# A change to a kernel

A Trainium2 kernel in raw Bass. Each change is traced through the code before it is run; then its result is given, and at the end why.

## The inputs

From the reference program:

~~~python
kernel_name = 'mk_recurrent_d4_jaxref_r8_7c1c13'
~~~

The reference program's inputs, by name, type and shape:

~~~text
L0_attn_x: float32 [16, 256, 128]
L0_attn_Wq: float32 [128, 128]
L0_attn_bq: float32 [128]
L0_attn_Wk: float32 [128, 128]
L0_attn_bk: float32 [128]
L0_attn_Wv: float32 [128, 128]
L0_attn_bv: float32 [128]
L0_attn_Wo: float32 [128, 128]
L0_attn_bo: float32 [128]
L0_attn_relpos_table: float32 [64, 128]
L0_attn_ln_gamma: float32 [128]
L0_attn_ln_beta: float32 [128]
L0_attn_Wrk: float32 [128, 128]
L0_attn_brk: float32 [128]
L0_attn_Wrq: float32 [128, 128]
L0_attn_brq: float32 [128]
L0_ffn_W_exp: float32 [128, 512]
L0_ffn_b_exp: float32 [512]
L0_ffn_up_weights: float32 [9, 256, 2, 2]
L0_ffn_up_bias: float32 [512]
L0_ffn_down_weights: float32 [9, 256, 2, 2]
L0_ffn_W_con: float32 [512, 128]
L0_ffn_b_con: float32 [128]
L0_ffn_down_bias: float32 [128]
L1_attn_W_q: float32 [128, 128]
L1_attn_W_k: float32 [128, 128]
L1_attn_W_v: float32 [128, 128]
L1_ffn_slot_init: float32 [64, 128]
L1_ffn_w1: float32 [256, 64]
L1_ffn_b1: float32 [64]
L1_ffn_w2: float32 [64, 64]
L1_ffn_b2: float32 [64]
L1_ffn_tau: float32 [1]
L1_ffn_Wih: float32 [384, 128]
L1_ffn_Whh: float32 [384, 128]
L1_ffn_bih: float32 [384]
L1_ffn_bhh: float32 [384]
L1_ffn_wq: float32 [128, 32]
L1_ffn_bq: float32 [32]
L1_ffn_wk: float32 [128, 32]
L1_ffn_bk: float32 [32]
L1_ffn_wv: float32 [128, 128]
L1_ffn_bv: float32 [128]
L1_ffn_ln_g: float32 [128]
L1_ffn_ln_b: float32 [128]
L1_ffn_wvp: float32 [128, 128]
L1_ffn_bvp: float32 [128]
L1_ffn_wo: float32 [128, 128]
L1_ffn_bo: float32 [128]
L2_attn_qkv: float32 [128, 3, 16, 64]
L2_attn_out_w: float32 [16, 64, 128]
L2_attn_rpe_bias: float32 [16, 256]
L2_ffn_wq: float32 [128, 128]
L2_ffn_wk: float32 [128, 128]
L2_ffn_wv: float32 [128, 128]
L2_ffn_wp: float32 [128, 128]
L2_ffn_wo: float32 [128, 128]
L2_ffn_ln1_g: float32 [128]
L2_ffn_ln1_b: float32 [128]
L2_ffn_ln2_g: float32 [128]
L2_ffn_ln2_b: float32 [128]
L2_ffn_sel_w: float32 [128, 32]
L2_ffn_keys: float32 [32, 128, 128]
L2_ffn_values: float32 [32, 128, 128]
L3_attn_ln_g: float32 [128]
L3_attn_ln_b: float32 [128]
L3_attn_f_in_w: float32 [512, 128]
L3_attn_f_conv_w: float32 [256, 4]
L3_attn_f_conv_b: float32 [256]
L3_attn_f_xproj_w: float32 [96, 256]
L3_attn_f_dt_w: float32 [256, 64]
L3_attn_f_dt_b: float32 [256]
L3_attn_f_Alog: float32 [256, 16]
L3_attn_f_D: float32 [256]
L3_attn_f_out_w: float32 [128, 256]
L3_attn_b_in_w: float32 [512, 128]
L3_attn_b_conv_w: float32 [256, 4]
L3_attn_b_conv_b: float32 [256]
L3_attn_b_xproj_w: float32 [96, 256]
L3_attn_b_dt_w: float32 [256, 64]
L3_attn_b_dt_b: float32 [256]
L3_attn_b_Alog: float32 [256, 16]
L3_attn_b_D: float32 [256]
L3_attn_b_out_w: float32 [128, 256]
L3_ffn_router_w: float32 [128, 16]
L3_ffn_router_b: float32 [16]
L3_ffn_w_gate: float32 [16, 128, 176]
L3_ffn_w_up: float32 [16, 128, 176]
L3_ffn_w_down: float32 [16, 176, 128]
L3_ffn_sw_gate: float32 [128, 176]
L3_ffn_sw_up: float32 [128, 176]
L3_ffn_sw_down: float32 [176, 128]
~~~

## The kernel

This version passes the check below. Parts that the changes do not touch are left out, as marked.

~~~python
from contextlib import ExitStack
import numpy as np
import concourse.bass as bass
from concourse import mybir
F32 = mybir.dt.float32
U32 = mybir.dt.uint32
BF16 = mybir.dt.bfloat16
ALU = mybir.AluOpType
ACT = mybir.ActivationFunctionType
AX_X = mybir.AxisListType.X
P = 128
T = 256
NB = 16
H = 16
BANK = 512
LN_EPS = 1e-5
MASKED = -1e30
class Scope:
    def __init__(self, nc, name):
        self.nc, self.name, self.ctx, self.nums = nc, f"{name}_{nc.next_id()}", ExitStack(), []
    def __enter__(self):
        return self
    def __exit__(self, *e):
        self.ctx.__exit__(*e)
        self.nc.reset_free_semaphores(sorted(self.nc.free_semaphores))
    def sb(self, name, shape, dt=F32):
        return self.ctx.enter_context(self.nc.sbuf_tensor(f"{self.name}_{name}", shape, dt))
    def banks(self, name, n=1):
        return self.ctx.enter_context(self.nc.psum_tensor(f"{self.name}_{name}_psum", [P, n, BANK], F32))
    def sems(self, names):
        got = [self.ctx.enter_context(self.nc.semaphore(f"{self.name}_{n}")) for n in names.split()]
        self.nums += [s.num for s in got]
        return got[0] if len(got) == 1 else got
    def barrier(self):
        lo, hi = min(self.nums), max(self.nums)
        assert hi - lo + 1 == len(self.nums), self.nums
        self.nc.all_engine_barrier(sems_to_clear=range(lo, hi + 1))
class Link:
    def __init__(self, engine, sem):
        self.engine, self.sem, self.n = engine, sem, 0
    def __call__(self, ins):
        self.n += 1
        ins.then_inc(self.sem, 1)
        self.engine.wait_ge(self.sem, self.n)
def make_constants(nc, scope):
    c = {
        "mean": scope.sb("mean", [P, P]), "center": scope.sb("center", [P, P]), "ones": scope.sb("ones", [P, P]), "ident": scope.sb("ident", [P, P]),
        "earlier": scope.sb("earlier", [P, P]), "eps": scope.sb("eps", [P, 1]), "eps_twice": scope.sb("eps_twice", [P, 1]),
    }
    with Scope(nc, "const") as s:
        filled = s.sems("filled")
        with nc.Block() as block:
            @block.gpsimd
            def _(pool):
                nc.gpsimd.memset(c["mean"][:], 1.0 / P)
                nc.gpsimd.memset(c["center"][:], -1.0 / P)
                nc.gpsimd.memset(c["ones"][:], 1.0)
                nc.gpsimd.memset(c["eps"][:], LN_EPS)
                nc.gpsimd.memset(c["eps_twice"][:], LN_EPS * LN_EPS)
                nc.gpsimd.memset(c["ident"][:], 0.0)
                nc.gpsimd.memset(c["earlier"][:], 1.0).then_inc(filled, 1)
                pool.wait_ge(filled, 1)
                nc.gpsimd.affine_select(out=c["ident"][:], in_=c["ident"][:], compare_op=ALU.not_equal, fill=1.0,
                                        base=0, pattern=[[-1, P]], channel_multiplier=1)
                nc.gpsimd.affine_select(out=c["center"][:], in_=c["center"][:], compare_op=ALU.not_equal, fill=1.0 - 1.0 / P,
                                        base=0, pattern=[[-1, P]], channel_multiplier=1)
                nc.gpsimd.affine_select(out=c["earlier"][:], in_=c["earlier"][:], compare_op=ALU.is_gt, fill=0.0,
                                        base=0, pattern=[[1, P]], channel_multiplier=-1).then_inc(filled, 1)
        s.barrier()
    return c
def column(v):
    return v.rearrange("(c p) -> p c", p=min(P, v.shape[0]))
def gate_and_norm(nc, c, x, xn, s=None, g=None, gate=False, norm=True, out=None, affine=None, again=None, loads=(), ahead=(), beside=None):
# ... lines 74 to 80 stand in the diff
            rs = q.sb("inv_dev", [P, N, W])
            cen = q.banks("centered", NC)
            var = beside["var"] if beside and "var" in beside else q.banks("var", NV)
# ... lines 84 to 90 stand in the diff
        def also(place, engine):
            if beside and place in beside:
# ... lines 93 to 98 stand in the diff
            @block.scalar
            def _(act):
                def square(k):
                    act.wait_ge(centered, k + 1)
                    if k >= NBUF:
                        act.wait_ge(var_ready, k - NBUF + 1)
                    nc.scalar.activation(sq[:, k % NBUF, :], cen[:, k % NC, :], ACT.Square).then_inc(squared, 1)
                def take_log(k):
                    act.wait_ge(var_ready, k + 1)
                    ins = nc.scalar.activation(rs[:, k, :], var[:, k % NV, :], ACT.Ln, bias=c["eps"][:])
                    if again is not None:
                        ins = nc.scalar.activation(rs2[:, k, :], var[:, k % NV, :], ACT.Ln, bias=c["eps_twice"][:],
                                                   scale=1.0 + LN_EPS)
                    ins.then_inc(logged, 1)
                def root(k):
                    act.wait_ge(logged, k + 1)
                    ins = nc.scalar.activation(rs[:, k, :], rs[:, k, :], ACT.Exp, scale=-0.5)
                    if again is not None:
                        ins = nc.scalar.activation(rs2[:, k, :], rs2[:, k, :], ACT.Exp, scale=-0.5)
                    ins.then_inc(rooted, 1)
                if gate:
# ... lines 120 to 133 stand in the diff
                if gate:
                    for k in range(N):
                        if on_pool(k):
                            pool.wait_ge(gated, k + 1)
                            nc.gpsimd.tensor_tensor(g[:, cols(k)], g[:, cols(k)], s[:, cols(k)], ALU.mult).then_inc(mixed_pool, 1)
# ... lines 139 to 144 stand in the diff
                    dve.wait_ge(gated, k + 1)
                    nc.vector.tensor_tensor(g[:, cols(k)], g[:, cols(k)], s[:, cols(k)], ALU.mult).then_inc(mixed_dve, 1)
# ... lines 147 to 164 stand in the diff
                    for k in range(N):
# ... lines 166 to 171 stand in the diff
                        dve.wait_ge(landed, 16 * len(loads))
                    for k in range(N + 1):
                        if k < N:
                            scale(k)
                        if k >= 1:
                            shift(k - 1)
                also("vector_last", dve)
            if norm:
                @block.tensor
                def _(pe):
                    def center(k):
# ... lines 183 to 189 stand in the diff
                        pe.wait_ge(squared, k + 1)
                        if k >= NV:
# ... lines 192 to 203 stand in the diff
                            pe.wait_ge(normed, k + 1)
                            beside["tensor"](pe, k, *own)
            @block.sync
            def _(sp):
                also("sync_first", sp)
                for dst, src in loads:
                    sp.dma_start(dst, src, allow_slow_non_contiguous=True).then_inc(landed, 16)
                for dst, src in ahead:
                    sp.dma_start(dst, src, allow_slow_non_contiguous=True).then_inc(ahead_in, 16)
                also("sync", sp)
                if out is not None:
                    for k in range(N):
                        sp.wait_ge(x_new, k + 1)
                        sp.dma_start(out[:, cols(k)], x[:, cols(k)]).then_inc(stored, 16)
                    sp.wait_ge(stored, 16 * N)
                if loads:
                    sp.wait_ge(landed, 16 * len(loads))
                if ahead:
                    sp.wait_ge(ahead_in, 16 * len(ahead))
        q.barrier()
class Butterfly:
    F, ST = 512, 9
    def __init__(self, scope, d):
        F = self.F
        self.d = d
        self.up, self.up_bias = scope.sb("up", [P, 2, F]), scope.sb("up_bias", [1, 2, F])
        self.down = scope.sb("down", [P, 2, F])
        self.w = scope.sb("stage_w", [P, 2, 2 * F])
        self.tmp, self.bias_tmp = scope.sb("tmp", [P, F]), scope.sb("bias_tmp", [1, F])
        self.bias_up = scope.sb("bias_up", [P, F // P])
        self.bias_out = scope.sb("bias_out", [P, 2])
        self.ops = []
        for h in range(2 * self.ST):
            i, k = h // 2, h % 2
            for n in range(6):
                for what in ("down",) if k else ("up", "up_bias"):
                    self.ops.append((h, what, self.ST - 1 - i if k else i, i, n))
    def first_of(self, h):
        return sum(1 for op in self.ops if op[0] < h)
    def loads(self):
        d = self.d
        return [(self.up[:, 0, :], d["W_exp"]), (self.down[:, 0, :], d["W_conT"]),
                (self.up_bias[:, 0, :], d["b_exp"].rearrange("(a n) -> a n", a=1)), (self.bias_up[:], column(d["up_bias"])),
                (self.bias_out[:, 0:1], column(d["b_con"])), (self.bias_out[:, 1:2], column(d["down_bias"]))]
    def weights(self, h):
        i, k = h // 2, h % 2
        src = self.d["down_weights"][self.ST - 1 - i] if k else self.d["up_weights"][i]
        return self.w[:, h % 2, :], src.rearrange("k r c -> (k r c)").unsqueeze(0).broadcast_to([P, 2 * self.F])
    def turn(self, eng, op):
        h, what, st, i, n = op
        rows = 1 if what == "up_bias" else P
        both = {"up": self.up, "up_bias": self.up_bias, "down": self.down}[what]
        size, nb = 2 ** st, self.F // (2 * 2 ** st)
        def split(t):
            return t.rearrange("p (m r n) -> p m r n", r=2, n=size)
        y, o = split(both[0:rows, i % 2, :]), split(both[0:rows, 1 - i % 2, :])
        m = split(self.tmp[0:rows, :]) if what != "up_bias" else split(self.bias_tmp[:])
        w = self.w[0:rows, h % 2, :].rearrange("p (m n r c) -> p m n r c", m=nb, n=size, r=2, c=2)
        r = n // 3
        def weight(cc):
            return w[:, :, :, cc, r] if what == "down" else w[:, :, :, r, cc]
        if n % 3 == 0:
            return eng.tensor_tensor(m[:, :, r, :], weight(1), y[:, :, 1, :], ALU.mult)
        if n % 3 == 1:
            return eng.tensor_tensor(o[:, :, r, :], weight(0), y[:, :, 0, :], ALU.mult)
        return eng.tensor_tensor(o[:, :, r, :], o[:, :, r, :], m[:, :, r, :], ALU.add)
def l0_attention(nc, c, d, tables, x, x_home, xn, s_out, scratch):
    WIN, HD, NG = 64, 8, 4
    NK = 3 * P
    SC = 1.0 / float(np.sqrt(HD * 3.0))
    NSEQ = xn.shape[1] // T
    NQ = NSEQ * NG
    LAST = NG * (NSEQ + 1)
    TOK = H * WIN
    with Scope(nc, "a0") as s:
        wq, wk, wv, wo = (s.sb(n, [P, P]) for n in ("Wq", "Wk", "Wv", "Wo"))
        vec = s.sb("vectors", [P, 8])
        pick, mask = s.sb("pick_head", [H, P]), s.sb("mask", [P, NG])
        shift_q, shift_k, shift_m = s.sb("shift_q", [P, 1]), s.sb("shift_k", [P, 1]), s.sb("shift_q_masked", [P, NG])
        rb = {"k": s.sb("rk_blocks", [P, 8, WIN]), "q": s.sb("rq_blocks", [P, 8, WIN])}
# ... lines 284 to 286 left out
        with Scope(nc, "a0t") as t:
# ... lines 288 to 293 left out
            step, filled, lower, selected, table, rel_in, rest_in, mm, root, x_in = t.sems(
                "step filled lower selected table rel_in rest_in mm root x_in")
            names = ["bv", "bo", "ln_gamma", "ln_beta", "bq", "bk", "brk", "brq"]
            with nc.Block() as block:
# ... lines 298 to 336 left out
                def _(act):
                    act.wait_ge(mm, 2)
                    nc.scalar.activation(rel2[:], pj[:, 1, 0:WIN], ACT.Sqrt, bias=c["eps"][:]).then_inc(root, 1)
                @block.vector
                def _(dve):
# ... lines 342 to 351 left out
                    dve.wait_ge(root, 1)
# ... lines 353 to 368 left out
        gate_and_norm(nc, c, x, xn, ahead=tables.loads() + [tables.weights(0), tables.weights(1)])
# ... lines 370 to 381 left out
        (qk_mm, v_mm, st_mm, bc_mm, y_mm, band_mm, logit_mm, tr_mm, pv_mm, qk_kept, v_kept, lo_kept, hi_kept, st_sb, o_ready,
         y_kept, q_masked, zeroed, masked, key_cut, logits, probs, pt_dve, pt_act, o_kept, inv_ok, turned_op, weight_in0, weight_in1,
         *ins_) = s.sems(
# ... lines 385 to 407 left out
        with nc.Block() as block:
            @block.tensor
            def _(pe):
# ... lines 411 to 436 left out
                def bands(n, p):
# ... lines 438 to 441 left out
                    if p is None:
# ... lines 443 to 473 left out
                def transpose(k, g):
                    pe.wait_ge(probs, 8 * k + 2 * g + 2)
                    if g == 0:
                        n = band_of(k)
                        pe.wait_ge(lo_kept, 4 * NSEQ if n is None else n + 1)
                    elif g == 1:
                        n = band_of(k)
                        pe.wait_ge(hi_kept, 4 * NSEQ if n is None else n + 1)
                        if n is None:
# ... lines 483 to 487 left out
                    if g == 0 and band_of(k) is None:
# ... lines 489 to 514 left out
                for p in range(LAST + 1):
# ... lines 516 to 528 left out
                    if band_of(p) is not None:
                        bands(band_of(p), p)
            @block.scalar
            def _(act):
                def keep(what, b):
                    if what == "qk":
                        act.wait_ge(qk_mm, b + 1)
                        if b:
                            act.wait_ge(band_mm, 4 * b)
                            act.wait_ge(q_masked, 5 * b)
                        nc.scalar.activation(kB[:], pj[:, 0, T:2 * T], ACT.Identity, bias=vec[:, 5:6]).then_inc(qk_kept, 1)
                        nc.scalar.activation(qB[:], pj[:, 0, 0:T], ACT.Identity, bias=vec[:, 4:5]).then_inc(qk_kept, 1)
                    elif what == "v":
                        act.wait_ge(v_mm, b + 1)
                        if b >= 2:
                            act.wait_ge(pv_mm, NG * (b - 1))
                        nc.scalar.activation(v[:, b % 2, :, :].rearrange("p a (j e) -> p a j e", e=40)[:, :, :, 0:HD],
                                             pj[:, 0, 0:T].rearrange("p (a j e) -> p a j e", a=8, j=NG),
                                             ACT.Copy).then_inc(v_kept, 1)
                    elif what == "y":
                        act.wait_ge(y_mm, b + 1)
                        nc.scalar.activation(s_out[:, toks(b)], pj[:, 0, 0:T], ACT.Identity, bias=vec[:, 1:2]).then_inc(y_kept, 1)
# ... lines 551 to 576 left out
                keep("qk", 0)
                for n in range(4):
                    keep_band(n)
                keep("v", 0)
                keep("qk", 1)
                for n in range(4, 6):
                    keep_band(n)
                for p in range(LAST + 1):
                    if p % NG == 2 and 0 <= p // NG - 1 < NSEQ:
                        keep_o(p // NG - 1)
                    for what, b in first(p):
                        keep(what, b)
# ... lines 589 to 595 left out
                    for what, b in second(p):
                        keep(what, b)
                    if p < NQ:
                        exps(p, 3)
                    if band_of(p) is not None:
                        keep_band(band_of(p))
            @block.vector
            def _(dve):
                def keep(what, b):
                    if what == "st":
                        dve.wait_ge(st_mm, b + 1)
                        if b:
                            dve.wait_ge(bc_mm, b)
                        nc.vector.tensor_copy(sums_t[:], pj[0:H, 0, 0:T]).then_inc(st_sb, 1)
                    elif what == "bc":
                        dve.wait_ge(bc_mm, b + 1)
                        dve.wait_ge(o_kept, b + 1)
                        if b:
                            dve.wait_ge(y_mm, b)
                        nc.vector.tensor_tensor(o_norm[:], pj[:, 0, 0:T], o_raw[:], ALU.mult).then_inc(o_ready, 1)
# ... lines 616 to 639 left out
                def turn_table():
                    n, op = next(ops, (None, None))
                    if op is None:
# ... lines 643 to 651 left out
                for p in range(LAST + 1):
                    if p % NG == 1 and 0 <= p // NG - 1 < NSEQ:
                        invert(p // NG - 1)
                    for what, b in first(p):
                        keep(what, b)
# ... lines 657 to 665 left out
                    if band_of(p) is not None:
                        keep_band(band_of(p))
            @block.sync
            def _(sp):
# ... lines 670 to 709 left out
                def write_and_load(n):
                    write(n)
                    while due[0] is not None and (tables.first_of(due[0] - 1) - 1) // 3 <= n - 6:
# ... lines 713 to 726 left out
                assert due[0] is None
            @block.gpsimd
            def _(pool):
                def mask_bands(b, j):
                    def keep(slab, start, n, base, sign, fill):
                        part = slab[:, j, :, start:start + n]
                        return nc.gpsimd.affine_select(out=part, in_=part, compare_op=ALU.is_ge, fill=fill, base=base,
                                                       pattern=[[0, 4], [-sign, n]], channel_multiplier=sign)
                    pool.wait_ge(key_in[j], 64 * (b + 1))
                    keep(B, 64, P, -1, 1, 0.0)
                    keep(B, 256, 64, -1, 1, 0.0).then_inc(key_cut, 1)
                    pool.wait_ge(query_in[j], 64 * (b + 1))
                    keep(A, 0, 64, 63, -1, 0.0)
                    keep(A, P + 64, P, -1, -1, 0.0).then_inc(zeroed, 1)
                    pool.wait_ge(zeroed, NG * b + j + 1)
                    keep(A, 0, P, 0, 1, MASKED)
                    keep(A, 2 * P, P, 0, 1, MASKED).then_inc(masked, 1)
# ... lines 744 to 761 left out
def l0_ffn(nc, c, tables, xn, g_out):
# ... lines 763 to 765 left out
    with Scope(nc, "f0m") as s:
# ... lines 767 to 769 left out
        W = BANK
# ... lines 771 to 775 left out
        made, turned, kept, biased, up_mm, acted, y_mm, y_out = s.sems("made turned kept biased up_mm acted y_mm y_out")
        with nc.Block() as block:
            @block.tensor
            def _(pe):
# ... lines 780 to 800 left out
                pe.wait_ge(kept, 2)
# ... lines 802 to 806 left out
            def _(act):
                act.wait_ge(kept, 1)
# ... lines 809 to 816 left out
            def _(dve):
# ... lines 818 to 820 left out
                nc.vector.tensor_tensor(bias_up[:], bias_up[:], tp[:, 1, 0:NF], ALU.add).then_inc(kept, 1)
                dve.wait_ge(turned, NF)
                nc.vector.tensor_copy(down[:].rearrange("p c n -> p (c n)"), tp[:, 0, :]).then_inc(kept, 1)
# ... lines 824 to 828 left out
def l2_attention(nc, c, d, vec, loads, ahead, beside, x, xn, s_out, g):
# ... lines 830 to 835 left out
    with Scope(nc, "a2") as s:
# ... lines 837 to 843 left out
        with Scope(nc, "a2t") as t:
# ... lines 845 to 867 left out
            gate_and_norm(nc, c, x, xn, s_out, g, gate=True, again=(g, vec[:, 0:1], vec[:, 1:2]), loads=loads, ahead=ahead,
                          beside={"sems": "rpe_in zeroed padded summed ready rows_out bias_in " + beside["sems"],
# ... lines 870 to 881 left out
        (proj_mm, qk_kept, v_kept, y_kept, logit_mm, logits, probs, inv, scaled, tr_mm, pt_kept, pv_mm, o_kept) = s.sems(
            "proj_mm qk_kept v_kept y_kept logit_mm logits probs inv scaled tr_mm pt_kept pv_mm o_kept")
# ... lines 884 to 903 left out
        made = {u: sum(1 for w in uses[:n + 1] if w[0] != "t") for n, u in enumerate(uses)}
        def toks(b):
            return slice(b * T, (b + 1) * T)
        with nc.Block() as block:
            @block.tensor
            def _(pe):
# ... lines 910 to 945 left out
                def transpose(u):
                    h = 4 * u[1] + u[2]
                    pe.wait_ge(scaled, h + 1)
# ... lines 949 to 980 left out
            def _(act):
                def keep(u):
                    i = u[2]
                    act.wait_ge(proj_mm, made[u])
                    dst = (qT, kT)[i % 2][:, 2 * (i // 2):2 * (i // 2) + 2, :].rearrange("p j t -> p (j t)")
                    nc.scalar.activation(dst, tb[:, place[u] % NB3, :], ACT.Copy).then_inc(qk_kept, 1)
# ... lines 987 to 1003 left out
                for u in first:
                    if u[0] == "qk":
                        keep(u)
                for p in range(NS + 2):
# ... lines 1008 to 1014 left out
                    for u in todo[0:1]:
                        keep(u)
                    if p < NS:
                        exps(p, 2)
                    for u in todo[1:2]:
                        keep(u)
# ... lines 1021 to 1023 left out
            def _(dve):
                def keep(u):
                    what, b, i = u
                    src = tb[:, place[u] % NB3, :]
                    dve.wait_ge(proj_mm, made[u])
                    if what == "v":
                        if b >= 2:
                            dve.wait_ge(pv_mm, ND * (b - 1))
                        nc.vector.tensor_copy(v[:, b % 2, i // 2, (i % 2) * BANK:(i % 2 + 1) * BANK], src).then_inc(v_kept, 1)
                    else:
                        nc.vector.tensor_copy(s_out[:, toks(b)], src[:, 0:T]).then_inc(y_kept, 1)
# ... lines 1035 to 1054 left out
                for u in first:
                    if u[0] == "v":
                        keep(u)
                for p in range(NS + 2):
                    mine = [u for u in beside(p) if u[0] != "qk"]
                    def take(some):
                        for u in some:
                            if u[0] == "t":
                                turn(p - 1, u[2])
                            else:
                                keep(u)
# ... lines 1066 to 1080 left out
            def _(pool):
                for p in range(NS):
                    for i in range(4):
# ... lines 1084 to 1089 left out
                        ins.then_inc(scaled, 1)
# ... lines 1091 to 1096 left out
    both = [np.concatenate(v, 0) for v in ((co, co), (si, -si), (si, co))]
    assert both[0].shape == (2 * half, n)
    return np.stack(both, 1).astype(np.float32)
def relative_attention(nc, c, tables, src, xa, out):
# ... lines 1101 to 1104 left out
    with Scope(nc, "r2") as s:
# ... lines 1106 to 1119 left out
        (qk_mm, v_mm, st_mm, bc_mm, y_mm, z_mm, logit_mm, tr_mm, pv_mm, q_sb, v_sb, probs, pt_lo, pt_hi, o_sb, k_sb, maxed, m_ready,
         inv_ok, st_sb, o_ready, y_out, q_masked, g_ready) = s.sems(
# ... lines 1122 to 1131 left out
        with nc.Block() as block:
# ... lines 1133 to 1256 left out
            def _(act):
                def keep(what, b):
                    if what == "qk":
                        act.wait_ge(qk_mm, b + 1)
                        if b:
                            act.wait_ge(q_masked, NG * b)
                        nc.scalar.activation(qs[:], zb[:, 0, 0:T], ACT.Copy, scale=float(HD) ** -0.5).then_inc(q_sb, 1)
                    elif what == "v":
                        act.wait_ge(v_mm, b + 1)
                        if b >= 2:
                            act.wait_ge(pv_mm, NG * (b - 1))
                        nc.scalar.activation(v[:, b % 2, :, :].rearrange("p a (j e) -> p a j e", e=40)[:, :, :, 0:HD],
                                             zb[:, 1, 0:T].rearrange("p (a j e) -> p a j e", a=8, j=NG),
                                             ACT.Copy).then_inc(v_sb, 1)
# ... lines 1271 to 1292 left out
                keep("qk", 0)
                keep("v", 0)
                for p in range(LAST + 1):
# ... lines 1296 to 1302 left out
                    for what, b in beside(p):
                        keep(what, b)
# ... lines 1305 to 1336 left out
            def _(dve):
                def keep(what, b):
                    if what == "qk":
                        dve.wait_ge(qk_mm, b + 1)
                        if b >= 2:
                            dve.wait_ge(logit_mm, 4 * NG * (b - 1))
                        nc.vector.tensor_copy(kc[:, b % 2, :], zb[:, 1, 0:T]).then_inc(k_sb, 1)
                    elif what == "st":
                        dve.wait_ge(st_mm, b + 1)
                        if b:
                            dve.wait_ge(bc_mm, b)
                        nc.vector.tensor_copy(sums_t[:], zb[0:H, 0, 0:T]).then_inc(st_sb, 1)
                    elif what == "bc":
                        dve.wait_ge(bc_mm, b + 1)
                        dve.wait_ge(o_sb, b + 1)
                        if b:
                            dve.wait_ge(y_mm, b)
                        nc.vector.tensor_tensor(o_norm[:], zb[:, 0, 0:T], o_raw[:], ALU.mult).then_inc(o_ready, 1)
                    elif what == "y":
                        dve.wait_ge(y_mm, b + 1)
                        nc.vector.tensor_tensor(out[:, toks(b)], src[:, toks(b)], zb[:, 0, 0:T], ALU.add).then_inc(y_out, 1)
# ... lines 1358 to 1376 left out
                keep("qk", 0)
# ... lines 1378 to 1380 left out
                for p in range(LAST + 1):
# ... lines 1382 to 1388 left out
                    for what, b in beside(p):
                        keep(what, b)
# ... lines 1391 to 1400 left out
def relu_experts(nc, c, d, weights, src, x2, out):
    E, TOPK, W = 32, 4, BANK
    NCH, NT = x2.shape[1] // W, W // P
# ... lines 1404 to 1406 left out
    with Scope(nc, "m2") as s:
        gate_rows = nc.dram_tensor("m2_gate_rows", (E, x2.shape[1]), F32).ap()
        spread = s.sb("gate_spread", [P, NG, GE, W])
        sel, rest, gate = (s.sb(n, [P, 2, NT, E]) for n in ("scores", "not_chosen", "gate"))
# ... lines 1411 to 1417 left out
        (sel_mm, scored, topped, top_cut, replaced, marked, gated, gate_mm, gate_kept, rows_out, h_mm, h_gated, o_mm, added,
         *spread_in) = s.sems("sel_mm scored topped top_cut replaced marked gated gate_mm gate_kept rows_out h_mm h_gated o_mm "
                              "added spread_in0 spread_in1 spread_in2")
        def cols(k):
            return slice(k * W, (k + 1) * W)
        with nc.Block() as block:
            @block.tensor
            def _(pe):
# ... lines 1426 to 1434 left out
                def turn_gate(k):
                    pe.wait_ge(gated, k + 1)
                    if k:
                        pe.wait_ge(gate_kept, k)
                    nc.tensor.transpose(tb[:, 0, 0:P], gate[:, k % 2, :, :].rearrange("p t e -> p (t e)"),
                                        c["ident"][:]).then_inc(gate_mm, 1)
                def hidden(k, e):
# ... lines 1442 to 1444 left out
                    mm(hp[:, n % NP, :], keys[:, e, :], x2[:, cols(k)], start=True, stop=True).then_inc(h_mm, 1)
# ... lines 1446 to 1464 left out
            def _(act):
                for k in range(NCH):
                    act.wait_ge(sel_mm, k + 1)
                    if k >= 2:
                        act.wait_ge(gated, k - 1)
# ... lines 1470 to 1476 left out
            def _(dve):
                def choose(k):
# ... lines 1479 to 1490 left out
                    nc.vector.tensor_tensor(gate[:, h, :, :], rest[:, h, :, :], sel[:, h, :, :], ALU.not_equal).then_inc(marked, 1)
                    dve.wait_ge(marked, k + 1)
                    nc.vector.tensor_tensor(gate[:, h, :, :], gate[:, h, :, :], sel[:, h, :, :], ALU.mult).then_inc(gated, 1)
# ... lines 1494 to 1502 left out
                def finish(k):
                    dve.wait_ge(o_mm, E * (k + 1))
                    nc.vector.tensor_tensor(out[:, cols(k)], src[:, cols(k)], ob[:, k % 2, :], ALU.add).then_inc(added, 1)
# ... lines 1506 to 1515 left out
            def _(sp):
# ... lines 1517 to 1521 left out
                def spread_gates(g):
# ... lines 1523 to 1527 left out
                    sp.dma_start(spread[:, g % NG, :, :], gate_rows[e:e + GE, cols(k)].unsqueeze(0).broadcast_to(
# ... lines 1529 to 1535 left out
def l3_attention(nc, c, d, router, route, x_res, xn, s_out, spare):
# ... lines 1537 to 1545 left out
    normed = s_out
    with Scope(nc, "a3") as s:
        vec = s.sb("vectors", [P, 2])
        scratch = nc.dram_tensor("a3_b_c_rows", (2, 2, NS, T), F32).ap()
        W = [{"in": s.sb(f"{x}_in", [P, 2 * DI]), "conv": s.sb(f"{x}_conv", [P, KC, DI]), "cb": s.sb(f"{x}_cb", [P, NK]),
# ... lines 1551 to 1553 left out
        E, TOPK, CAP, PER, NT = route.E, route.TOPK, route.CAP, route.PER, route.NT
# ... lines 1555 to 1574 left out
        both, slot = (table(dtuT[1][:, q, :, :].rearrange("p c e -> p (c e)")) for q in range(2))
# ... lines 1576 to 1580 left out
        keep, from_row, dest = s.sb("keep", [P, NT, TOPK]), s.sb("from_row", [P, NT, TOPK]), s.sb("dest", [P, NT, TOPK])
# ... lines 1582 to 1617 left out
        with Scope(nc, "a3r") as r:
            rt = r.banks("router", 2)
            gate_and_norm(nc, c, x_res, xn, s_out, spare, gate=True, again=(normed, vec[:, 0:1], vec[:, 1:2]),
                          loads=[(vec[:, i:i + 1], column(d[v])) for i, v in enumerate(("ln_g", "ln_b"))],
                          beside={"sems": "weights_in A_exp log_mm", "sync": load_weights, "vector_between": fold_conv,
# ... lines 1623 to 1638 left out
        (cleared, tokens_lo, tokens_hi, turned_mm, lo_taken, hi_taken, step, exped, picked, count_mm, counted,
         indexed) = s.sems("cleared tokens_lo tokens_hi turned_mm lo_taken hi_taken step exped picked count_mm counted "
                           "indexed")
        c_rd = [s.sems(f"c_rd{i}") for i in range(NCS)]
        (u_mm, z_mm, low_mm, b_mm, dt_mm, dtuT_mm, dbu_mm, y_mm, yzd_mm, out_mm, tx_sb, u_act, z_raw, z_sb, low_sb, b_sb,
         dt_raw, dt_exp, dt_log, dtuT_sb, yzd_sb, dA_sb, bc_st, scanned, hc_dve, gated, summed, diag_sb, dt_sb, dtu_sb,
         hc_pool, ud_sb) = s.sems(
            "u_mm z_mm low_mm b_mm dt_mm dtuT_mm dbu_mm y_mm yzd_mm out_mm tx_sb u_act z_raw z_sb low_sb b_sb "
            "dt_raw dt_exp dt_log dtuT_sb yzd_sb dA_sb bc_st scanned hc_dve gated summed diag_sb dt_sb dtu_sb "
            "hc_pool ud_sb")
        def cols(U):
            return slice(U // 2 * W2, (U // 2 + 1) * W2)
# ... lines 1651 to 1657 left out
        with nc.Block() as block:
            @block.tensor
            def _(pe):
                mm = nc.tensor.matmul
                def source(N):
                    return (normed[:, cols(N)], tx[:])[N % 2]
# ... lines 1664 to 1675 left out
                def turn_back(V, k):
                    if k == 0:
                        pe.wait_ge(gated, 2 * V + 2)
# ... lines 1679 to 1753 left out
                def sum_states(g):
                    U, j = g // STEPS, g % STEPS
                    m, k = j // 2, j % 2
                    if m == 0:
                        if U:
                            pe.wait_ge(gated, 2 * (U - 1) + k + 1)
# ... lines 1760 to 1803 left out
                for g in range(LAST + 1):
                    U, j = g // STEPS, g % STEPS
                    N, V = U + 1, U - 1
# ... lines 1807 to 1835 left out
            def _(act):
                ac = nc.scalar.activation
                def reverse(N):
                    if N >= 3:
                        act.wait_ge(z_mm, 2 * (N - 2) + 2)
                    ac(by_seq(tx[:]), by_seq(normed[:, cols(N)])[:, :, ::-1], ACT.Copy).then_inc(tx_sb, 1)
# ... lines 1842 to 1932 left out
                for g in range(LAST + 1):
                    U, j = g // STEPS, g % STEPS
                    N, V = U + 1, U - 1
# ... lines 1936 to 2051 left out
            def _(dve):
# ... lines 2053 to 2082 left out
                def place():
                    gate = route.gate
# ... lines 2085 to 2087 left out
                    for k in range(TOPK):
                        link(tt(gate[:, :, k], best[:, k, :], inv[:], ALU.mult))
# ... lines 2090 to 2102 left out
                    link(ts(keep[:], from_row[:], float(CAP), None, ALU.is_lt))
# ... lines 2104 to 2107 left out
                    link(tt(gate[:], gate[:], keep[:], ALU.mult))
                    link(tt(dest[:], from_row[:], spare_row[:], ALU.subtract))
                    link(tt(dest[:], dest[:], keep[:], ALU.mult))
# ... lines 2111 to 2131 left out
                def gate(V, k):
# ... lines 2133 to 2135 left out
                    tt(z, yT[:, k, :].rearrange("p (i e) -> p i e", e=P), z, ALU.mult).then_inc(gated, 1)
                def finish_out(V):
# ... lines 2138 to 2140 left out
                    tt(s_out[:, cols(V)], (xn, s_out)[V % 2][:, cols(V)], pj[:, 0, :], ALU.add).then_inc(summed, 1)
# ... lines 2142 to 2145 left out
                for g in range(LAST + 1):
                    U, j = g // STEPS, g % STEPS
                    V = U - 1
# ... lines 2149 to 2151 left out
                    if V >= 0:
                        if j in (1, 2):
                            gate(V, j - 1)
                        if j == 10:
                            finish_out(V)
                gate(UNITS - 1, 0)
                gate(UNITS - 1, 1)
                finish_out(UNITS - 1)
        s.barrier()
class Route:
    def __init__(self, nc, s, tokens):
# ... lines 2163 to 2166 left out
        self.gate, self.dest_u = s.sb("gate", [P, self.NT, self.TOPK]), s.sb("dest", [P, self.NT, self.TOPK], U32)
# ... lines 2168 to 2177 left out
def l3_ffn(nc, c, d, route, xn, g_out):
    E, TOPK, PER, NT = route.E, route.TOPK, route.PER, route.NT
# ... lines 2180 to 2183 left out
    with Scope(nc, "f3") as s:
# ... lines 2185 to 2194 left out
        tr, gp, upp, op = s.banks("turned", 2), s.banks("gate", 2), s.banks("up", 2), s.banks("o", 2)
        (turn_mm, turn_sb, g_mm, u_mm, silued, hidden, o_mm, o_sb, weighed, combined, back_mm, added, id_made, id_sb, goal_sb, x_in,
         shared_in, loaded) = s.sems(
            "turn_mm turn_sb g_mm u_mm silued hidden o_mm o_sb weighed combined back_mm added id_made id_sb goal_sb x_in "
            "shared_in loaded")
        rows_in = [s.sems(f"rows_in{m}") for m in range(QUADS)]
        y_in = [s.sems(f"y_in{m}") for m in range(QUADS)]
        sent = [s.sems(f"sent{i}") for i in range(NSENT)]
        y_out = [s.sems(f"y_out{i}") for i in range(NX)]
# ... lines 2204 to 2208 left out
        with nc.Block() as block:
# ... lines 2210 to 2279 left out
            def _(act):
# ... lines 2281 to 2297 left out
                for n in range(NT):
# ... lines 2299 to 2302 left out
                    nc.scalar.activation(acc[:, n % NG, :], two[:, n, 0, 0:P], ACT.Copy,
                                         scale=route.gate[:, n, 0:1]).then_inc(weighed, 1)
# ... lines 2305 to 2326 left out
            def _(dve):
# ... lines 2328 to 2350 left out
                def combine(n):
                    dve.wait_ge(y_in[n // 4], 16 * TOPK)
                    dve.wait_ge(weighed, n + 1)
                    stt(out=acc[:, n % NG, :], in0=two[:, n, 1, 0:P], scalar=route.gate[:, n, 1:2], in1=acc[:, n % NG, :],
# ... lines 2355 to 2417 left out
def l1_layer(nc, c, da, d, x, xn, s_out, g_out):
# ... lines 2419 to 2424 left out
    with Scope(nc, "l1") as s:
        W = s.sb("W_kqv", [P, 3, P])
# ... lines 2427 to 2462 left out
        gate_and_norm(nc, c, x, xn, s_out, g_out, gate=True, ahead=loads,
                      beside={"sems": "ones_set zeros_set selected", "pool": constants})
# ... lines 2465 to 2477 left out
        ae, aT, y, yc, ysq, rs, svT, sv = B7, B8, B9, B0, B2, B3, B5, B8
# ... lines 2479 to 2483 left out
        (h_mm, xt_mm, lg_mm, sit_mm, alT_mm, kq_mm, v_mm, feat_mm, qb_mm, si_mm, rz_mm, n_mm, q_mm, k_mm, vv_mm, att_mm,
         aT_mm, comm_mm, mean_mm, var_mm, svT_mm, sv_mm, out_mm,
         h_act, xt_sb, exped, alT_sb, kq_sb, si_sb, r_act, z_act, n_act, q_sb, k_sb, vv_sb, att_exp, aT_sb, squared, logged,
         rooted, svT_sb, sv_sb, ss_log, ss_exp, s_act, g_act,
         topped, replaced, shifted, marked, inverted, scaled, u_ready, s_new, att_max, att_norm, y_ready, centered, y_norm,
         kv_sb, ss_sb, inv_ok, feat_sb, step, s_dve, g_dve, masked, alphaed, sq_sb, diag_sb) = s.sems(
            "h_mm xt_mm lg_mm sit_mm alT_mm kq_mm v_mm feat_mm qb_mm si_mm rz_mm n_mm q_mm k_mm vv_mm att_mm "
            "aT_mm comm_mm mean_mm var_mm svT_mm sv_mm out_mm "
            "h_act xt_sb exped alT_sb kq_sb si_sb r_act z_act n_act q_sb k_sb vv_sb att_exp aT_sb squared logged "
            "rooted svT_sb sv_sb ss_log ss_exp s_act g_act "
            "topped replaced shifted marked inverted scaled u_ready s_new att_max att_norm y_ready centered y_norm "
# ... lines 2495 to 2536 left out
        with nc.Block() as block:
            @block.tensor
            def _(pe):
# ... lines 2540 to 2593 left out
                def turn_slots(H):
                    pe.wait_ge(scaled, H + 1)
# ... lines 2596 to 2642 left out
                def variance(H):
                    pe.wait_ge(squared, H + 1)
                    mm(ps[:, B[H], :], c["mean"][:], ysq[H][:], start=True, stop=True).then_inc(var_mm, 1)
# ... lines 2646 to 2740 left out
                variance(0)
# ... lines 2742 to 2748 left out
                variance(1)
# ... lines 2750 to 2765 left out
            def _(act):
# ... lines 2767 to 2813 left out
                def square(H):
                    act.wait_ge(centered, H + 1)
                    ac(ysq[H][:], yc[H][:], ACT.Square).then_inc(squared, 1)
                def log_var(H):
                    act.wait_ge(var_mm, H + 1)
                    ac(rs[H][:], ps[:, B[H], :], ACT.Ln, bias=c["eps"][:]).then_inc(logged, 1)
                def root(H):
                    act.wait_ge(logged, H + 1)
                    ac(rs[H][:], rs[H][:], ACT.Exp, scale=-0.5).then_inc(rooted, 1)
# ... lines 2823 to 2885 left out
                square(0)
# ... lines 2887 to 2890 left out
                root(0)
                root_ss()
                take_values(0)
                square(1)
                take_out(0)
                log_var(1)
                root(1)
# ... lines 2898 to 2942 left out
            def _(dve):
# ... lines 2944 to 2980 left out
                def scale(H):
# ... lines 2982 to 2986 left out
                    tt(four(si_sm[H][:]), four(ps[:, B[H], :]), n.unsqueeze(2).broadcast_to([P, 4, P]), ALU.mult).then_inc(scaled, 1)
# ... lines 2988 to 3012 left out
                def center(H):
                    dve.wait_ge(mean_mm, H + 1)
                    tt(yc[H][:], y[H][:], ps[:, A[H], :], ALU.subtract).then_inc(centered, 1)
                def norm_y(H):
                    dve.wait_ge(rooted, H + 1)
                    tt(y[H][:], yc[H][:], rs[H][:], ALU.mult).then_inc(y_norm, 1)
# ... lines 3019 to 3068 left out
                center(0)
# ... lines 3070 to 3079 left out
                center(1)
# ... lines 3081 to 3092 left out
def relative_tables(s, d):
# ... lines 3094 to 3101 left out
    twice = [(slice(0, 64), slice(64 * i, 64 * i + 64)) for i in range(2)] + [(slice(64, P), slice(64 * i, 64 * i + 64))
                                                                             for i in range(2)]
    loads = [(t[:], d[n]) for t, n in ((wq, "wq"), (wk, "wk"), (wv, "wv"), (wo, "wo"), (wpos, "wpT"))]
    loads += [(rot[dst, 0, r.start // 64, :], trig[r, 0, :]) for dst, r in twice]
    loads += [(rot[dst, 1, 1 - r.start // 64, :], trig[r, 1, :]) for dst, r in twice]
    loads += [(key_trig[dst, r.start // 64, :], trig[r, 2, :]) for dst, r in twice]
    def constants(pool, *sems):
        filled, lower, selected = sems[-3:]
# ... lines 3110 to 3122 left out
    def head_mask(dve, *sems):
        dve.wait_ge(sems[-1], 1)
        nc.vector.reduce_sum(mask[:], ones[:].rearrange("p g j -> p j g"), axis=AX_X)
    return (((wq, wk, wv, wo, wpos), rot, key_trig, pick, mask, v), loads,
            {"sems": "filled lower selected", "pool": constants, "vector_last": head_mask})
def third_layer(nc, c, da, d, x, xn, s, g):
    E = 32
    with Scope(nc, "f2") as f:
# ... lines 3131 to 3135 left out
        x2 = f.sb("normed", [P, xn.shape[1]])
# ... lines 3137 to 3141 left out
def build(nc, d, out):
# ... lines 3143 to 3145 left out
    with Scope(nc, "main") as m:
        x, xn, s, g = (m.sb(name, [P, n]) for name in ("x", "xn", "s", "g"))
# ... lines 3148 to 3155 left out
        gate_and_norm(nc, c, x, xn, s, g, gate=True, norm=False, out=out)
# ... lines 3157 to 3173 left out
~~~

## The check

Each version is built for the chip and then run in the instruction-level simulator with its race detector on. The run must end, and the outputs must be finite and agree with the reference within bounds. A version can fail by a data race, a semaphore race, a deadlock, NaN or inf, wrong values, a read of memory that it has not written, or a refusal by the build. The simulator fills memory that was never written with NaN and refuses most reads of bytes that still belong to an earlier tile.

## Change 1, to the kernel above

~~~diff
--- before.py
+++ after.py
@@ -74,7 +74,7 @@
     W = BANK
     N = x.shape[1] // W
     NBUF, NC, NV = 3, 6, 2
-    groups = [range(0, NC), range(NC, N)]
+    BEHIND = 2
     with Scope(nc, "norm") as q:
         if norm:
             sq = q.sb("squares", [P, NBUF, W])
@@ -84,7 +84,7 @@
         if again is not None:
             rs2 = q.sb("inv_dev_twice", [P, N, W])
         (stored, landed, ahead_in, gated, mixed_pool, mixed_dve, x_new, centered, squared, var_ready, logged, rooted, normed,
-         twice, *own) = q.sems("stored landed ahead_in gated mixed_pool mixed_dve x_new centered squared var_ready logged rooted normed twice"
+         twice, kept, scaled, *own) = q.sems("stored landed ahead_in gated mixed_pool mixed_dve x_new centered squared var_ready logged rooted normed twice kept scaled"
                          + (" " + beside["sems"] if beside else ""))
         def cols(k):
             return slice(k * W, (k + 1) * W)
@@ -93,6 +93,8 @@
                 beside[place](engine, *own)
         def on_pool(k):
             return norm or k % 2 == 1
+        def scaled_by_pool(k):
+            return again is None and k % 3 == 2
         def before(k):
             return sum(1 for i in range(k + 1) if on_pool(i) == on_pool(k))
         with nc.Block() as block:
@@ -120,14 +122,13 @@
                     for k in range(N):
                         nc.scalar.activation(g[:, cols(k)], g[:, cols(k)], ACT.Silu).then_inc(gated, 1)
                 if norm:
-                    for tiles in groups:
-                        for k in tiles:
-                            square(k)
-                            if k - 1 in tiles:
-                                take_log(k - 1)
-                        take_log(tiles[-1])
-                        for k in tiles:
-                            root(k)
+                    for k in range(N):
+                        square(k)
+                        if k >= 1:
+                            take_log(k - 1)
+                    take_log(N - 1)
+                    for k in range(N):
+                        root(k)
                     also("scalar", act)
             @block.gpsimd
             def _(pool):
@@ -139,6 +140,12 @@
                     if beside:
                         pool.wait_ge(mixed_pool, before(N - 1))
                 also("pool", pool)
+                if norm and again is None:
+                    for k in range(N):
+                        if scaled_by_pool(k):
+                            pool.wait_ge(kept, k + 1)
+                            pool.wait_ge(rooted, k + 1)
+                            nc.gpsimd.tensor_tensor(xn[:, cols(k)], xn[:, cols(k)], rs[:, k, :], ALU.mult).then_inc(scaled, 1)
             @block.vector
             def _(dve):
                 def product(k):
@@ -147,18 +154,27 @@
                 def add(k):
                     dve.wait_ge(mixed_pool if on_pool(k) else mixed_dve, before(k))
                     nc.vector.tensor_tensor(x[:, cols(k)], x[:, cols(k)], g[:, cols(k)], ALU.add).then_inc(x_new, 1)
+                def keep(k):
+                    dve.wait_ge(centered, k + 1)
+                    nc.vector.tensor_copy(xn[:, cols(k)], cen[:, k % NC, :]).then_inc(kept, 1)
                 def scale(k):
+                    if scaled_by_pool(k):
+                        return
+                    dve.wait_ge(kept, k + 1)
                     dve.wait_ge(rooted, k + 1)
                     if again is not None:
-                        nc.vector.scalar_tensor_tensor(out=again[0][:, cols(k)], in0=cen[:, k % NC, :], scalar=again[1],
+                        nc.vector.scalar_tensor_tensor(out=again[0][:, cols(k)], in0=xn[:, cols(k)], scalar=again[1],
                                                        in1=rs2[:, k, :], op0=ALU.mult, op1=ALU.mult).then_inc(twice, 1)
-                    nc.vector.tensor_tensor(xn[:, cols(k)], cen[:, k % NC, :], rs[:, k, :], ALU.mult).then_inc(normed, 1)
+                        dve.wait_ge(twice, k + 1)
+                    nc.vector.tensor_tensor(xn[:, cols(k)], xn[:, cols(k)], rs[:, k, :], ALU.mult).then_inc(normed, 1)
                 def shift(k):
                     if affine is not None:
-                        dve.wait_ge(normed, k + 1)
+                        if scaled_by_pool(k):
+                            dve.wait_ge(scaled, sum(1 for i in range(k + 1) if scaled_by_pool(i)))
+                        else:
+                            dve.wait_ge(normed, sum(1 for i in range(k + 1) if not scaled_by_pool(i)))
                         nc.vector.tensor_scalar(xn[:, cols(k)], xn[:, cols(k)], affine[0], affine[1], ALU.mult, ALU.add)
                     if again is not None:
-                        dve.wait_ge(twice, k + 1)
                         nc.vector.tensor_scalar(again[0][:, cols(k)], again[0][:, cols(k)], again[2], None, ALU.add)
                 also("vector_first", dve)
                 if gate:
@@ -166,6 +182,11 @@
                         if not on_pool(k):
                             product(k)
                         add(k)
+                        if norm and k >= BEHIND:
+                            keep(k - BEHIND)
+                if norm:
+                    for k in range(N - BEHIND if gate else 0, N):
+                        keep(k)
                 also("vector_between", dve)
                 if norm:
                     if loads:
@@ -183,7 +204,8 @@
                         if gate:
                             pe.wait_ge(x_new, k + 1)
                         if k >= NC:
-                            pe.wait_ge(normed, k - NC + 1)
+                            pe.wait_ge(kept, k - NC + 1)
+                            pe.wait_ge(squared, k - NC + 1)
                         nc.tensor.matmul(cen[:, k % NC, :], c["center"][:], x[:, cols(k)], start=True,
                                          stop=True).then_inc(centered, 1)
                     def variance(k):
@@ -192,12 +214,11 @@
                             pe.wait_ge(logged, k - NV + 1)
                         nc.tensor.matmul(var[:, k % NV, :], c["mean"][:], sq[:, k % NBUF, :], start=True,
                                          stop=True).then_inc(var_ready, 1)
-                    for tiles in groups:
-                        for k in tiles:
-                            center(k)
-                            if k - 1 in tiles:
-                                variance(k - 1)
-                        variance(tiles[-1])
+                    for k in range(N):
+                        center(k)
+                        if k >= 1:
+                            variance(k - 1)
+                    variance(N - 1)
                     if beside and "tensor" in beside:
                         pe.wait_ge(logged, N)
                         for k in range(N):
~~~

### Trace

1. Hunks in order.
   - `groups` goes and `BEHIND = 2` comes.
   - Two semaphores, `kept` and `scaled`, are added before `*own`.
   - `scaled_by_pool(k)` is defined: true when `again is None` and k % 3 == 2.
   - ACT loses its two groups: all squares and logs first, then all roots.
   - Pool gains in-place products on `xn` with `rs`.
   - DVE gains `keep(k)`, copying `cen` bank k % 6 into `xn`. `scale` now reads `xn`, and `shift` has new wait counts.
   - The gate loop calls `keep(k - BEHIND)`, with the remaining keeps after it.
   - PE `center` waits on `kept` and `squared` instead of `normed`.
   - PE loses its groups.

2. Loop coverage of `keep`. With x of 16 × 256 = 4096 columns, N = 8.
   - With gate, k = 2..7 gives keep(0)..keep(5), then `range(N - BEHIND, N)` gives 6 and 7: each tile once, in order.
   - Without gate, `range(0, 8)` gives all eight.
   - With `norm=False` (the call in `build`), `if norm and k >= BEHIND`, `if norm:` and `if norm and again is None` skip everything, so the unallocated `cen` and `rs` are not touched.

3. Does the merged PE/ACT order cycle?
   - PE runs center(0), center(1), variance(0), center(2), variance(1), and so on. ACT runs square(0), square(1), log(0), square(2), log(1).
   - variance(2) needs squared 3 and logged 1. ACT reaches square(2) after log(0), which needs var_ready 1, already issued by PE.
   - square(3) needs var_ready 1. variance(k-1) needs logged k-2, and log(k-3) precedes square(k-1) on ACT. No cycle there.
   - center(6) needs kept 1 and squared 1. keep(0) follows add(2) on DVE and needs only centered 1; square(0) follows ACT's Silus, which wait on nothing printed.
   - center(7) needs kept 2 and squared 2. Then keep(6), keep(7), square(6), square(7) follow. The last trip, variance(7), needs squared 8 and logged 6, and log(5) comes after square(6). No cycle in these loops.

4. Can DVE stall PE through `x_new`? add(k) precedes keep(k-2), and center(k-2) needs x_new k-1, already incremented. The variances ahead of it need ACT only. `BEHIND` leaves no backward dependence.

5. In-place scaling, again not None. The `scalar_tensor_tensor` reads `xn` and writes `again[0]`, incrementing `twice`. Then `dve.wait_ge(twice, k + 1)` stands before the product overwrites `xn`. `shift(k-1)` runs after scale(k), whose wait for twice k+1 covers tile k-1, so removing the old wait in `shift` loses nothing. Operands are SBUF tensors and a scalar vector, legal on VectorE.

6. In-place scaling, again None. Pool takes k = 2 and 5. It waits `kept` k+1 and `rooted` k+1, so the DVE copy and ACT's final `rs` are complete. Its operands are SBUF only, so the ban on GpSimd touching PSUM is respected. DVE tiles 0, 1, 3, 4, 6, 7 raise `normed` to 6 in total. The affine waits follow: tile 2 waits scaled 1, tile 3 waits normed 3 (tiles 0, 1, 3), tile 5 waits scaled 2, tile 7 waits normed 6. All are reachable and each count has one producing engine.

7. `pe.wait_ge(normed, k + 1)` in the tensor hook still counts to N = 8. With again None and a "tensor" hook, 6 would never reach 8. The printed `l1_layer` call has only "pool"; `l3_attention` and `l2_attention` pass `again`, so their `normed` reaches 8. Calls that are left out cannot be judged. Among the printed calls, no hang arises.

8. `xn` is written earlier than before. Could `g` or `s` still be in use? keep writes `xn` only; `build` declares x, xn, s and g as distinct tensors. `again[0]` is g or s_out, written in `scale` after every add, and each add waits for its mixed product. Hooks that might read `xn` are left out.

9. Reuse of `cen` banks. center(6) writes bank 0, read by square(0) on ACT and keep(0) on DVE; both `kept` 1 and `squared` 1 are awaited. Write after read is closed. The banks total is 6 + 2 = 8, unchanged.

10. Are the two readers of one `cen` bank ordered against each other?
    - ACT: `act.wait_ge(centered, k + 1)`, then `ACT.Square` reading `cen[:, k % NC, :]`.
    - DVE: `dve.wait_ge(centered, k + 1)`, then `tensor_copy` reading `cen[:, k % NC, :]`.
    - For tile 0, both wait centered 1 and read bank 0, all 128 partitions, 512 columns. DVE does not wait `squared`, and ACT does not wait `kept`.
    - Formerly the DVE read waited `rooted` k+1, which ACT issued after logged, var_ready and squared of tile k, so it came after square(k).
    - Tile 7 is the same: keep(7) and square(7) both start from centered 8 on bank 1. With gate False, as in `l0_attention`, both engines go tile by tile behind the same semaphore, which makes overlap likely.
    - The Trainium skill's PSUM page says ScalarE and VectorE accessing one bank and quadrant at once raise PSUM_COLLISION, reads against reads included, and colliding readers mostly get wrong data. It asks for a semaphore guard by bank.
    - No semaphore supplies that order. Elsewhere the printed code gives the two engines separate banks: in `relative_attention`, "qk" reads `zb[:, 0]` on ACT and `zb[:, 1]` on DVE from one `qk_mm`.

11. Remaining: `var` banks. variance(k) waits logged k-1 before overwriting bank k % 2, and ACT alone reads it. `sq` slot k % 3 is guarded by var_ready k-2. `rs` has N slots, so deferring all roots overwrites nothing.

12. Weighing: the counts, loops and in-place updates all close on printed lines. What stays open is the unordered pair square(k)/keep(k) on the same PSUM bank, for every tile and every normalising call. Both accesses are reads, so a detector that looks only at writes would let it by; that keeps a sizeable chance of passing. Hidden hook calls are a lesser doubt. The forecast is a PSUM bank conflict between ACT and DVE at the first tiles of the first norm.

Verdict before the run: it fails with a data race (chance of passing: 42 in 100).

### Result

The version failed with a data race.

~~~text
PsumBankConflict: PSUM bank conflict (core 0): Activation READ(norm_213_centered_psum) and the earlier DVE READ(norm_213_centered_psum) both use PSUM bank 0, partitions 0-31, and nothing orders them: the earlier instruction is DVE instruction #20 and engine Activation is only synchronized with DVE instructions through #19.
Prior Instruction I-281 : DVE TensorCopy wait:S[norm_213_centered]>=1 out=[dt.float32@main_49_xn_set:[[4096, 128], [1, 512]]] in=[dt.float32@norm_213_centered_psum_set:[[3072, 128], [1, 512]]]  update:S[norm_213_kept]++1
Current Instruction I-218 : ACT Activation wait:S[norm_213_centered]>=1 out=[dt.float32@norm_213_squares_set:[[1536, 128], [1, 512]]] in=[dt.float32@norm_213_centered_psum_set:[[3072, 128], [1, 512]], 0, 1, 0] func=ActivationFunctionType.Square  update:S[norm_213_squared]++1
~~~

## Trying a fix

Step 10 found this. I-281 is `keep`'s copy and I-218 is `square`'s Activation; both wait only for `centered` 1 and read PSUM bank 0, so ACT knows DVE through #19, not #20. Waiting for `squared` in `keep` orders every tile without delaying ACT behind DVE's adds.

~~~diff
--- before.py
+++ after.py
@@ -156,5 +156,5 @@
                     nc.vector.tensor_tensor(x[:, cols(k)], x[:, cols(k)], g[:, cols(k)], ALU.add).then_inc(x_new, 1)
                 def keep(k):
-                    dve.wait_ge(centered, k + 1)
+                    dve.wait_ge(squared, k + 1)
                     nc.vector.tensor_copy(xn[:, cols(k)], cen[:, k % NC, :]).then_inc(kept, 1)
                 def scale(k):
~~~

`squared` k + 1 follows square(k), which itself waited for `centered` k + 1, so the copy comes after both the matmul and the other read. Reuse of a bank still waits for `kept` and `squared`. The added edge closes no cycle: square(k - 2) needs only `x_new` k - 1 and earlier squares, variances and logs, while DVE has already issued add(k). A left-out hook that touches `xn` early remains the main risk. Chance of passing: 86 in 100.

The patched version passed the check.

The run confirms that `squared` in `keep` clears the conflict and that the build and outputs hold; a chip was not tried. The patch cures the fault and gives up the overlap of the two reads. The forecast's "needs only" leaves out ACT's eight Silus, which precede every square in a gated call, so the first keeps wait for them too; they wait on nothing printed. It also leaves out that `center(6)` and `center(7)` wait for `kept` 1 and 2; DVE issues those copies before `keep(6)` and `keep(7)`, so no cycle follows. PE's own `squared` wait is now implied by `kept`.

## Why change 1 failed

The deciding rule is on the Trainium skill's PSUM page: two engines may not access one bank and quadrant together, reads against reads included. Before the change, the DVE read in `scale` waited on `rooted`, which ACT reaches through `logged`, `var_ready` and `squared` of that tile.

On a chip, overlapping reads would raise the collision error and mostly return wrong data, by the same page. That overlap itself was not run.

The trace in hindsight. Step 10 decided it: it compared the waits of the two readers and traced the lost order back to `rooted`.

Step 12's doubt, that a detector looking only at writes would let the pair by, is settled: two READs were refused.

The hooks left open in steps 7 and 8 rested on left-out lines. The patched version keeps the same `normed` counts and writes `xn` in `keep` before scaling, and it passes, so neither trips this check. The loop, count and in-place findings of steps 3, 5 and 6 also fit that pass. The reason in step 5 does not reach the last tile, since there is no scale(8): shift(7) is covered by scale(7), which waited for `twice` 8.

To carry over. When a change moves a PSUM read to an earlier wait, check that it is still ordered, before or after, against every other engine's access to that bank and quadrant, reads included; one producer semaphore that releases two consumers does not order them against each other.
